# A change to a kernel

A Trainium2 kernel in raw Bass. Each change is traced through the code before it is run; then its result is given, and at the end why.

## The inputs

From the reference program:

~~~python
kernel_name = 'mk_recurrent_d1_jaxref_r8_135a6a'
_drawn_inputs = setup_inputs
def setup_inputs(seed: int=0):
    np.random.seed(seed)
    _w = jnp.asarray
    def _L0_attn_setup():
        import jax, jax.numpy as jnp
        import numpy as np
        NH = 16
        key = jax.random.key(seed)
        ks = jax.random.split(key, 5)
        B, T, D = (2, 256, 256)
        scale = 0.02
        return {'x': jax.random.normal(ks[0], (B, T, D), dtype=jnp.float32), 'Wq': jax.random.normal(ks[1], (D, D), dtype=jnp.float32) * scale, 'Wk': jax.random.normal(ks[2], (D, D), dtype=jnp.float32) * scale, 'Wv': jax.random.normal(ks[3], (D, D), dtype=jnp.float32) * scale, 'Wo': jax.random.normal(ks[4], (D, D), dtype=jnp.float32) * scale}
    _L0_attn_in = _L0_attn_setup()
    def _L0_ffn_setup():
        import jax, jax.numpy as jnp
        import numpy as np
        DIM = 256
        HID = 704
        ZERO_POINT = 128.0
        def _qlinear(x, wq, scale):
            W = (wq.astype(jnp.float32) - ZERO_POINT) * scale[:, None]
            return jnp.einsum('bsd,hd->bsh', x, W)
        key = jax.random.key(seed)
        ks = jax.random.split(key, 7)
        B, S = (4, 256)
        sg = jax.random.uniform(ks[1], (HID,)) * (0.02 / np.sqrt(DIM)) + 0.0001
        su = jax.random.uniform(ks[3], (HID,)) * (0.02 / np.sqrt(DIM)) + 0.0001
        sd = jax.random.uniform(ks[5], (DIM,)) * (0.02 / np.sqrt(HID)) + 0.0001
        return {'x': jax.random.normal(ks[0], (B, S, DIM), dtype=jnp.float32), 'wq_gate': jax.random.randint(ks[2], (HID, DIM), 0, 32, dtype=jnp.int32), 's_gate': sg, 'wq_up': jax.random.randint(ks[4], (HID, DIM), 0, 32, dtype=jnp.int32), 's_up': su, 'wq_down': jax.random.randint(ks[6], (DIM, HID), 0, 32, dtype=jnp.int32), 's_down': sd}
    _L0_ffn_in = _L0_ffn_setup()
    _d = {'L0_attn_x': _L0_attn_in['x'], 'L0_attn_Wq': _L0_attn_in['Wq'], 'L0_attn_Wk': _L0_attn_in['Wk'], 'L0_attn_Wv': _L0_attn_in['Wv'], 'L0_attn_Wo': _L0_attn_in['Wo'], 'L0_ffn_wq_gate': _L0_ffn_in['wq_gate'], 'L0_ffn_s_gate': _L0_ffn_in['s_gate'], 'L0_ffn_wq_up': _L0_ffn_in['wq_up'], 'L0_ffn_s_up': _L0_ffn_in['s_up'], 'L0_ffn_wq_down': _L0_ffn_in['wq_down'], 'L0_ffn_s_down': _L0_ffn_in['s_down']}
    _x0 = _d['L0_attn_x']
    _d['L0_attn_x'] = jax.random.normal(jax.random.fold_in(jax.random.key(seed), 1), (4, 512, 256), dtype=_x0.dtype)
    del _x0
    return _d
def setup_inputs(seed=0):
    import zlib
    import numpy as np
    out = dict(_drawn_inputs(seed))
    spreads = {}
    factors = {'L0_attn_Wq': 8.0,
     'L0_attn_Wk': 8.0,
     'L0_attn_Wv': 8.0,
     'L0_attn_Wo': 8.0,
     'L0_ffn_s_gate': 8.0,
     'L0_ffn_s_up': 8.0,
     'L0_ffn_s_down': 8.0}
    for name, (base, spread) in spreads.items():
        noise = np.random.default_rng([zlib.crc32(name.encode()), seed]).standard_normal(out[name].shape)
        drawn = base * np.exp(spread * noise) if base else spread * noise
        out[name] = jnp.asarray(drawn.astype(out[name].dtype))
    for name, factor in factors.items():
        out[name] = (out[name] * factor).astype(out[name].dtype)
    return out
~~~

## The kernel

This version passes the check below. Parts that the changes do not touch are left out, as marked.

~~~python
from contextlib import ExitStack
import concourse.bass as bass
from concourse import mybir
ALU = mybir.AluOpType
ACT = mybir.ActivationFunctionType
F32 = mybir.dt.float32
F32R = mybir.dt.float32r
BF16 = mybir.dt.bfloat16
I32 = mybir.dt.int32
P = 128
B, T, D = 4, 512, 256
NH, HD = 16, 16
HID = 704
KD = D // P
TT = T // P
HT = -(-HID // P)
HIDP = HT * P
GH = 4
NG = NH // GH
HH = NH // 2
UNITS = GH * TT
SLOTS = 10
RC = T // HD
ROWC = 3 * HD
# ... lines 25 to 28 left out
LOWEST = -3e38
MAGIC = float(0x5F3759DF)
NEWTON = 4
LN_STEPS = 2 * TT + 3 + 3 * NEWTON
# ... lines 33 to 39 stand in the diff
def slot_blocks(k):
    if k < GH:
# ... lines 42 to 48 left out
def build(nc, x, wqkvT, woT, wgT, wuT, wdT, sg, su, sd, out):
    with ExitStack() as ctx:
        def sb(name, shape, dt=F32):
            return ctx.enter_context(nc.sbuf_tensor(name, shape, dt))
        def sem(name):
            return ctx.enter_context(nc.semaphore(name))
        ps = ctx.enter_context(nc.psum_tensor("ps", [P, 8, 512], F32))
        qp = sb("qp", [P, NH, T], F32R)
        kp = sb("kp", [P, NH, T], F32R)
        pt = sb("pt", [P, SLOTS, T])
        vt = sb("vt", [P, TT, NH, HD + 1])
        xin = sb("xin", [P, TT, D])
        xh = sb("xh", [P, KD, T], F32R)
        xl = sb("xl", [P, KD, T], F32R)
        wh = sb("wh", [P, KD, 3 * D], F32R)
        wl = sb("wl", [P, KD, 3 * D], F32R)
# ... lines 65 to 68 left out
        wdh = sb("wdh", [P, HT, D], F32R)
        wdl = sb("wdl", [P, HT, D], F32R)
        hh = sb("hh", [P, HT, T], F32R)
        hl = sb("hl", [P, HT, T], F32R)
        xn = sb("xn", [P, TT, D])
        zbuf = sb("zbuf", [P, 3, T])
        zs = zbuf[:, 0, :]
        zc = zbuf[:, 1, :]
        lc = zbuf[:, 2, :]
        rl = sb("rl", [P, RC])
# ... lines 79 to 81 left out
        u = sb("u", [P, TT, D])
        fth = sb("fth", [P, D])
        tri = sb("tri", [P, T], BF16)
# ... lines 85 to 91 stand in the diff
        mv = sb("mv", [P, TT, 2])
        nw = sb("nw", [P, 4, TT])
        nwi = sb("nwi", [P, 2, TT], I32)
        sgt = sb("sgt", [P, 3, HT])
        hsg = sb("hsg", [P, HT])
        qk_dram = nc.dram_tensor("qk_scratch", [2, 2, HH, 2, HD, T], F32, kind="Internal").ap()
        z_dram = nc.dram_tensor("z_scratch", [NG, P, T], F32, kind="Internal").ap()
        rl_dram = nc.dram_tensor("rl_scratch", [2, HH, T], F32, kind="Internal").ap()
        zero_dram = nc.dram_tensor("zero_scratch", [2, HH, T], F32, kind="Internal").ap()
        x_loaded = sem("x_loaded")
# ... lines 102 to 108 stand in the diff
        l_loaded = [sem("l_loaded_a"), sem("l_loaded_b")]
        rl_stored = sem("rl_stored")
        z_loaded = [sem("z_loaded_a"), sem("z_loaded_b")]
        res_loaded, out_stored = sem("res_loaded"), sem("out_stored")
        consts, pool_step, gu_float, wd_float = map(sem, ("consts", "pool_step", "gu_float", "wd_float"))
        qp_zero, kp_zero, kp_ones, dve_const = map(sem, ("qp_zero", "kp_zero", "kp_ones", "dve_const"))
        hi_done, lo_done, sc_step = map(sem, ("hi_done", "lo_done", "sc_step"))
        ln_step, xn_done, xt_ready, xhi_done, xlo_done = map(
            sem, ("ln_step", "xn_done", "xt_ready", "xhi_done", "xlo_done"))
        qk_ready, qhi_done, qlo_done, v_ready, v_done = map(
            sem, ("qk_ready", "qhi_done", "qlo_done", "v_ready", "v_done"))
# ... lines 120 to 133 stand in the diff
        raw_o = flat[:, n_qkv:n_qkv + n_o]
        raw_gu = flat[:, n_qkv + n_o:n_qkv + n_o + n_gu]
# ... lines 136 to 141 stand in the diff
        @block.sync
        def _(sp):
            sp.dma_start(xin[:], x[0].rearrange("(i p) d -> p i d", p=P)).then_inc(x_loaded, 16)
# ... lines 145 to 152 left out
            sp.dma_start(sgt[:, 1, :], su).then_inc(sc_loaded, 16)
            sp.dma_start(sdb[:], sd.rearrange("(a d) -> a d", a=1).to_broadcast([P, D])).then_inc(sd_loaded, 16)
            sp.wait_ge(qp_zero, 1)
# ... lines 156 to 184 stand in the diff
                sp.wait_ge(rl_stored, 16 * (2 * b + half + 1))
                sp.dma_start(lc, rl_dram[half].rearrange("h (o n) -> h o n", o=1).to_broadcast([HH, HD, T])
                             ).then_inc(z_loaded[half], 16)
            def c_rows(b, g):
                sp.wait_ge(ct_copied, NG * b + g + 1)
                sp.dma_start(qp[ROWC:ROWC + 2, GH * g:GH * (g + 1), :].bitcast(F32),
                             ctr[:].bitcast(F32)).then_inc(c_loaded, 16)
            def store_out(b, p):
                sp.wait_ge(out_done, 2 * b + p + 1)
                sp.dma_start(out[b].rearrange("(i p) d -> p i d", p=P)[:, 2 * p:2 * p + 2, :],
# ... lines 195 to 201 stand in the diff
                    sp.dma_start(buf[again:again + HD, heads, :].bitcast(F32),
                                 qk_dram[w, half, :, 0].rearrange("h d n -> d h n")).then_inc(pack_loaded[half], 16)
# ... lines 204 to 236 stand in the diff
            sp.wait_ge(out_stored, 32 * B)
        @block.tensor
        def _(pe):
            def split3(dst, lh, ll, rh, rl, start, stop):
                nc.tensor.matmul(dst, lh, rh, start=start, stop=False)
                nc.tensor.matmul(dst, lh, rl, start=False, stop=False)
                return nc.tensor.matmul(dst, ll, rh, start=False, stop=stop)
# ... lines 244 to 271 stand in the diff
                        for k in range(KD):
                            rows = slice(i * P, (i + 1) * P)
                            dst = ps[:, ST0 + n, (i % 2) * D:(i % 2 + 1) * D]
                            last = split3(dst, xh[:, k, rows], xl[:, k, rows], wh[:, k, 2 * D:], wl[:, k, 2 * D:],
                                          k == 0, k == KD - 1)
                    last.then_inc(v_ready, 1)
            def gate_up(b, m, between=None):
                banks = (GA, GB) if m % 2 == 0 else (MI, BZ)
# ... lines 280 to 295 stand in the diff
                        if between and (w, k) != (1, 1):
                            between(2 * w + k)
                last.then_inc(gu_ready, 1)
                if between:
                    between(3)
            def maxima_slot(b, g, k):
                if k == 0 and g % 2 == 0:
                    pe.wait_ge(pack_loaded[g // 2], 16 * 5 * (b + 1))
# ... lines 304 to 322 stand in the diff
                                            kp[:, h, 0:w], start=True, stop=True)
# ... lines 324 to 336 stand in the diff
                        for k in range(2):
                            dst = ps[:, SM0 + n, (i % 2) * D:(i % 2 + 1) * D]
                            last = split3(dst, zh[:, k, rows], zl[:, k, rows], woh[:, k, :], wol[:, k, :],
                                          k == 0, k == 1)
                    last.then_inc(o_ready, 1)
# ... lines 342 to 357 left out
            def values(b, g, js, stage):
# ... lines 359 to 363 left out
                for j in js:
                    for a in range(GH):
                        k, c = SLOT_OF[a, j]
                        last = nc.tensor.matmul(ps[32 * a:32 * a + HD + 1, BZ, j * P:],
# ... lines 368 to 420 stand in the diff
            nc.scalar.copy(wh[:].rearrange("p k n -> p (k n)"), raw_qkv).then_inc(hi_done, 1)
            act_e.wait_ge(wo_loaded, 16)
            nc.scalar.copy(woh[:].rearrange("p k n -> p (k n)"), raw_o).then_inc(hi_done, 1)
            def split_gu_hi():
                for w in range(2):
                    act_e.wait_ge(gu_float, w + 1)
                    nc.scalar.copy(guh[:, w].rearrange("p k n -> p (k n)"),
                                   raw_gu[:, w * KD * HIDP:(w + 1) * KD * HIDP]).then_inc(hi_done, 1)
            def split_x(b):
                for k in range(KD):
                    act_e.wait_ge(xt_ready, KD * b + k + 1)
                    if k == 0 and not first(b):
# ... lines 433 to 474 stand in the diff
                if first(b):
                    act_e.wait_ge(wd_float, 1)
                    nc.scalar.copy(wdh[:].rearrange("p m n -> p (m n)"), raw_d).then_inc(hi_done, 1)
                    act_e.wait_ge(lo_done, 5)
                for g in range(NG):
                    for k in range(SLOTS):
                        act_e.wait_ge(st_ready, SLOTS * (NG * b + g) + k + 1)
                        if k in (0, 4, 8) and not (first(b) and g == 0):
# ... lines 483 to 502 stand in the diff
            pool.reg_mov(spare, 1)
            nc.gpsimd.memset(ident[:], 0.0).then_inc(pool_step, 1)
# ... lines 505 to 520 left out
            def split_z(b, half):
# ... lines 522 to 528 left out
                nc.gpsimd.tensor_tensor(zl[:, half, :], zc, zh[:, half, :].bitcast(F32),
# ... lines 530 to 537 stand in the diff
                    carry(pool, spare)
                    nc.gpsimd.tensor_scalar(hh[:, m, :], act[:, m % 2, :], 1.0, 1.0, ALU.mult, ALU.mult).then_inc(hhi_done, 1)
                    pool.wait_ge(hhi_done, HT * b + m + 1)
                    nc.gpsimd.tensor_tensor(hl[:, m, :], act[:, m % 2, :], hh[:, m, :].bitcast(F32),
                                            ALU.subtract).then_inc(hlo_done, 1)
                if first(b):
# ... lines 544 to 551 stand in the diff
                        step = (4, 3, 2)[k // GH]
                        diag = blocks[:, 0:4:step, :] if k >= GH else blocks[:, 0:1, :]
                        carry(pool, spare)
                        nc.gpsimd.affine_select(out=diag, in_=diag, compare_op=ALU.is_ge, fill=0.0, base=0,
# ... lines 556 to 570 stand in the diff
                s = [LN_STEPS * b]
                def step(ins, wait=True):
                    s[0] = s[0] + 1
                    ins.then_inc(ln_step, 1)
                    if wait:
# ... lines 576 to 582 stand in the diff
                for i in range(TT):
                    step(nc.vector.bn_aggr(mv[:, i, :], stats[:, i, :]), i == TT - 1)
# ... lines 585 to 595 left out
            def split_gu_lo():
                for w in range(2):
                    dve.wait_ge(hi_done, 3 + w)
                    nc.vector.tensor_tensor(gul[:, w].rearrange("p k n -> p (k n)"),
                                            raw_gu[:, w * KD * HIDP:(w + 1) * KD * HIDP],
                                            guh[:, w].rearrange("p k n -> p (k n)").bitcast(F32),
                                            ALU.subtract).then_inc(lo_done, 1)
            def invert_sums(b, half):
                if half or not first(b):
                    dve.wait_ge(zn_done, 2 * b + half)
                dve.wait_ge(l_loaded[half], 16 * (b + 1))
                nc.vector.reciprocal(rl[:], rl[:]).then_inc(rl_done, 1)
            def norm_z(b, half):
                dve.wait_ge(z_loaded[half], 48 * (b + 1))
                nc.vector.tensor_tensor(zc, zc, lc, ALU.mult).then_inc(zn_done, 1)
            def hidden(b, m):
                gbank, ubank = (GA, GB) if m % 2 == 0 else (MI, BZ)
                a = act[:, m % 2, :]
                n = HT * b + m + 1
                dve.wait_ge(tanh_done, n)
                nc.vector.scalar_tensor_tensor(a, a, 1.0, ps[:, gbank, :], ALU.add, ALU.mult).then_inc(gate_done, 1)
                dve.wait_ge(gate_done, n)
                nc.vector.scalar_tensor_tensor(a, ps[:, ubank, :], sgt[:, 2, m:m + 1], a,
                                               ALU.mult, ALU.mult).then_inc(h_done, 1)
# ... lines 620 to 631 left out
            def negate(b, g):
                n = NG * b + g + 1
# ... lines 634 to 648 stand in the diff
                    dve.wait_ge(o_ready, k)
# ... lines 650 to 656 left out
            def yield_wait(b, n):
                if n == 0:
                    if isinstance(b, int) and b == B - 1:
# ... lines 660 to 675 stand in the diff
                for k in range(KD):
# ... lines 677 to 726 stand in the diff
                                    ALU.subtract).then_inc(lo_done, 1)
            dve.wait_ge(hi_done, 2)
            nc.vector.tensor_tensor(wol[:].rearrange("p k n -> p (k n)"), raw_o,
                                    woh[:].rearrange("p k n -> p (k n)").bitcast(F32),
# ... lines 731 to 741 stand in the diff
def kernel(**inputs):
    import numpy as np
    import concourse.bacc as bacc
    from concourse.bass_utils import run_bass_kernel_spmd as run
# ... lines 746 to 752 stand in the diff
        "wuT": np.pad(a["ffn_wq_up"].T, ((0, 0), (0, pad))),
        "wdT": np.pad(a["ffn_wq_down"].T, ((0, pad), (0, 0))),
# ... lines 755 to 765 left out
~~~

## The check

Each version is built for the chip and then run in the instruction-level simulator with its race detector on. The run must end, and the outputs must be finite and agree with the reference within bounds. A version can fail by a data race, a semaphore race, a deadlock, NaN or inf, wrong values, a read of memory that it has not written, or a refusal by the build. The simulator fills memory that was never written with NaN and refuses most reads of bytes that still belong to an earlier tile. The race detector takes semaphore waits and drains, with what follows from them, as order. Queue order serves between TensorE's matmuls and transposes, except in the row-tile case below; on another engine it does not order a compute instruction's write after an earlier compute instruction's read, whatever the distance. It also counts as data races, when nothing orders them, two engines on one PSUM bank and 32-partition quadrant, reads included; two matmuls from different row tiles of one tiling mode into one bank and quadrant; and two Pool instructions in which different Q7 cores both read or both write the same 16 partitions, the cores being counted from each operand's start partition. A wait on an engine's compute instruction covers its earlier compute instructions. Most reads of SBUF or PSUM bytes last written under another tensor's name are refused, padding included.

## Change 1, to the kernel above

~~~diff
--- before.py
+++ after.py
@@ -33,7 +33,8 @@
 SM0, SM1, ST0, ST1, BZ, GA, GB, MI = range(8)
 MAX_RING = ((SM0, SM1, ST0, ST1), (SM0, SM1, GA))
 ST_RING = (GB, ST0, ST1)
-QK_BANKS = (MI, SM0, SM1, MI)
+QK_BANKS = (GA, SM0, GA, SM1)
+TILE_SLOTS = {m: [divmod(4 * (m - 1) + q, SLOTS) for q in range(4)] for m in range(1, HT)}
 def max_bank(g, k):
     ring = MAX_RING[g // 2]
     return ring[(SLOTS * g + k) % 4] if g < 2 else ring[k % 3]
@@ -85,7 +86,6 @@
         ident = sb("ident", [P, P])
         sdb = sb("sdb", [P, D])
         cn = sb("cn", [P, P])
-        cr = sb("cr", [P, UNITS], F32R)
         ctr = sb("ctr", [32, P], F32R)
         mx = sb("mx", [P, UNITS])
         stats = sb("stats", [P, TT, 6])
@@ -102,7 +102,7 @@
         wqkv_loaded, wo_loaded, gu_loaded, wd_loaded = map(
             sem, ("wqkv_loaded", "wo_loaded", "gu_loaded", "wd_loaded"))
         sc_loaded, sd_loaded, zero_stored = map(sem, ("sc_loaded", "sd_loaded", "zero_stored"))
-        qk_stored = [sem("qk_stored_a"), sem("qk_stored_b")]
+        qk_stored = [sem(f"qk_stored_{c}") for c in range(4)]
         pack_loaded = [sem("pack_loaded_a"), sem("pack_loaded_b")]
         c_loaded = sem("c_loaded")
         z_stored = sem("z_stored")
@@ -120,14 +120,14 @@
         gu_ready, tanh_done, gate_done, h_done, hhi_done, hlo_done = map(
             sem, ("gu_ready", "tanh_done", "gate_done", "h_done", "hhi_done", "hlo_done"))
         f_ready, f_done, fth_done, u_done = map(sem, ("f_ready", "f_done", "fth_done", "u_done"))
-        sm_ready, max_done, cr_done, cn_done, ct_ready, ct_copied = map(
-            sem, ("sm_ready", "max_done", "cr_done", "cn_done", "ct_ready", "ct_copied"))
+        sm_ready, max_done, cn_done, ct_ready, ct_copied = map(
+            sem, ("sm_ready", "max_done", "cn_done", "ct_ready", "ct_copied"))
         st_ready, exp_done, mask_done, pv_done, z_copied = map(
             sem, ("st_ready", "exp_done", "mask_done", "pv_done", "z_copied"))
         rl_done, zn_done, zhi_done, o_ready, o_used, out_done = map(
             sem, ("rl_done", "zn_done", "zhi_done", "o_ready", "o_used", "out_done"))
         zlo_done = [sem("zlo_done_a"), sem("zlo_done_b")]
-        stage = [pt[:, 2 * c:2 * c + 2, :] for c in range(4)]
+        stage = [act[:], xn[:].rearrange("p i d -> p (i d)").rearrange("p (s n) -> p s n", s=2)] * 2
         flat = pt[:].rearrange("p s n -> p (s n)")
         n_qkv, n_o, n_gu = KD * 3 * D, KD * D, 2 * KD * HIDP
         raw_qkv = flat[:, 0:n_qkv]
@@ -136,6 +136,8 @@
         raw_d = zbuf[:].rearrange("p a n -> p (a n)")
         def first(b):
             return isinstance(b, int) and b == 0
+        def last(b):
+            return isinstance(b, int) and b == B - 1
         def carry(engine, register):
             engine.reg_alu(register, register, 1, ALU.bitwise_or)
         block = ctx.enter_context(nc.Block())
@@ -156,29 +158,30 @@
             sp.dma_start(zero_dram, qp[64:66, 0:HH, :].bitcast(F32)).then_inc(zero_stored, 16)
             sp.wait_ge(kp_zero, 1)
             sp.wait_ge(dve_const, 1)
-            sp.dma_start(kp[ROWC:ROWC + 2, :, :].bitcast(F32), act[0:HD, :, :]).then_inc(kp_ones, 16)
+            sp.dma_start(kp[ROWC:ROWC + 2, :, :].bitcast(F32), u[0:HD, :, :]).then_inc(kp_ones, 16)
             sp.dma_start(raw_d.bitcast(I32).rearrange("p (m n) -> p m n", m=HT),
                          wdT.rearrange("(m p) n -> p m n", p=P)).then_inc(wd_loaded, 16)
             sp.wait_ge(zero_stored, 16)
             sp.wait_ge(kp_ones, 16)
-            def z_trip(b, g):
-                half, part = g // 2, 64 * (g % 2)
+            def store_z(b, g):
                 sp.wait_ge(z_copied, NG * b + g + 1)
                 sp.dma_start(z_dram[g], zs).then_inc(z_stored, 16)
                 sp.wait_ge(z_stored, 16 * (NG * b + g + 1))
+            def load_z(b, g):
+                half, part = g // 2, 64 * (g % 2)
                 if g == 0 and not first(b):
                     sp.wait_ge(zlo_done[1], b)
                 if g == 2:
                     sp.wait_ge(zlo_done[0], b + 1)
                 rows = z_dram[g].rearrange("(a r) n -> a r n", a=GH)
                 sp.dma_start(zbuf[part:part + 64, 1, :], rows[:, 0:HD, :]).then_inc(z_loaded[half], 16)
-                if g % 2 == 1:
-                    if g == 3:
-                        sp.wait_ge(rl_stored, 16 * (2 * b + 1))
-                    elif not first(b):
-                        sp.wait_ge(rl_stored, 32 * b)
-                    sums = z_dram[g - 1:g + 1].rearrange("g (a r) (d c) -> (g a) r d c", a=GH, c=RC)
-                    sp.dma_start(rl[:], sums[:, HD, :, :]).then_inc(l_loaded[half], 16)
+            def load_sums(b, half):
+                if half == 1:
+                    sp.wait_ge(rl_stored, 16 * (2 * b + 1))
+                elif not first(b):
+                    sp.wait_ge(rl_stored, 32 * b)
+                sums = z_dram[2 * half:2 * half + 2].rearrange("g (a r) (d c) -> (g a) r d c", a=GH, c=RC)
+                sp.dma_start(rl[:], sums[:, HD, :, :]).then_inc(l_loaded[half], 16)
             def rl_trip(b, half):
                 sp.wait_ge(rl_done, 2 * b + half + 1)
                 sp.dma_start(rl_dram[half], rl[:]).then_inc(rl_stored, 16)
@@ -195,7 +198,10 @@
                              xin[:, 2 * p:2 * p + 2, :]).then_inc(out_stored, 16)
             def stack(b, half):
                 heads = slice(HH * half, HH * (half + 1))
-                sp.wait_ge(qk_stored[half], 64 * (b + 1))
+                if not first(b):
+                    sp.wait_ge(st_ready, NG * SLOTS * b - (0 if half else 2 * SLOTS))
+                for c in (2 * half, 2 * half + 1):
+                    sp.wait_ge(qk_stored[c], 32 * (b + 1))
                 for w, buf, both, again in ((0, qp, 0, 2 * HD), (1, kp, HD, 0)):
                     sp.dma_start(buf[both:both + 2 * HD, heads, :].bitcast(F32),
                                  qk_dram[w, half].rearrange("h s d n -> (s d) h n")).then_inc(pack_loaded[half], 16)
@@ -204,33 +210,46 @@
                 sp.dma_start(qp[ROWC:ROWC + 2, heads, :].bitcast(F32), zero_dram).then_inc(pack_loaded[half], 16)
             def batch(b):
                 if not first(b):
-                    sp.wait_ge(st_ready, NG * SLOTS * b)
-                stack(b, 0)
-                if not first(b):
-                    rl_trip(b - 1, 1)
+                    store_z(b - 1, 3)
+                    load_sums(b - 1, 1)
                 stack(b, 1)
                 if not first(b):
-                    sp.wait_ge(xn_done, TT * (b + 1))
-                    sp.dma_start(xin[:], x[b - 1].rearrange("(i p) d -> p i d", p=P)).then_inc(res_loaded, 16)
+                    load_z(b - 1, 2)
+                    load_z(b - 1, 3)
+                    rl_trip(b - 1, 1)
                 c_rows(b, 0)
-                if not first(b):
-                    store_out(b - 1, 0)
-                    store_out(b - 1, 1)
-                c_rows(b, 1)
                 if first(b):
                     sp.wait_ge(xn_done, TT)
                 else:
+                    store_out(b - 1, 0)
+                    store_out(b - 1, 1)
                     sp.wait_ge(out_stored, 32 * b)
-                sp.dma_start(xin[:], x[b + 1].rearrange("(i p) d -> p i d", p=P)).then_inc(x_loaded, 16)
-                for g in range(NG):
-                    if g + 2 < NG:
-                        c_rows(b, g + 2)
-                    if g == 2:
-                        rl_trip(b, 0)
-                    z_trip(b, g)
+                sp.dma_start(xin[:], x[B - 1 if last(b) else b + 1].rearrange("(i p) d -> p i d", p=P)
+                             ).then_inc(x_loaded, 16)
+                c_rows(b, 1)
+                c_rows(b, 2)
+                store_z(b, 0)
+                load_z(b, 0)
+                c_rows(b, 3)
+                store_z(b, 1)
+                load_z(b, 1)
+                load_sums(b, 0)
+                if not last(b):
+                    sp.wait_ge(xn_done, TT * (b + 2))
+                    sp.dma_start(xin[:], x[b].rearrange("(i p) d -> p i d", p=P)).then_inc(res_loaded, 16)
+                rl_trip(b, 0)
+                store_z(b, 2)
+                if not last(b):
+                    stack(b + 1, 0)
+            stack(0, 0)
             batch(0)
-            with sp.Fori(1, B) as b:
+            with sp.Fori(1, B - 1) as b:
                 batch(b)
+            batch(B - 1)
+            store_z(B - 1, 3)
+            load_sums(B - 1, 1)
+            load_z(B - 1, 2)
+            load_z(B - 1, 3)
             rl_trip(B - 1, 1)
             store_out(B - 1, 0)
             store_out(B - 1, 1)
@@ -244,28 +263,25 @@
             def transpose_x(b):
                 pe.wait_ge(xn_done, TT * (b + 1))
                 if not first(b):
-                    pe.wait_ge(ct_copied, NG * b)
+                    pe.wait_ge(max_done, NG * SLOTS * b)
                 for k in range(KD):
                     for i in range(TT):
                         last = nc.tensor.transpose(ps[:, SM0 + k, i * P:(i + 1) * P],
                                                    xn[:, i, k * P:(k + 1) * P], ident[:])
                     last.then_inc(xt_ready, 1)
-            def project_qk(b):
-                pe.wait_ge(xlo_done, KD * (b + 1))
-                if first(b):
-                    pe.wait_ge(hi_done, 1)
-                    pe.wait_ge(lo_done, 1)
-                for c, bank in enumerate(QK_BANKS):
-                    half, which = c // 2, c % 2
-                    if c == 0 and not first(b):
-                        pe.wait_ge(f_done, TT * b)
-                    if c == 3:
-                        pe.wait_ge(qlo_done, 4 * b + 1)
-                    col = which * D + half * P
-                    for k in range(KD):
-                        last = split3(ps[:, bank, :], wh[:, k, col:col + P], wl[:, k, col:col + P],
-                                      xh[:, k, :], xl[:, k, :], k == 0, k == KD - 1)
-                    last.then_inc(qk_ready, 1)
+            def project_qk(b, c):
+                if c == 0:
+                    pe.wait_ge(xlo_done, KD * (b + 1))
+                    if first(b):
+                        pe.wait_ge(hi_done, 1)
+                        pe.wait_ge(lo_done, 1)
+                if c == 2:
+                    pe.wait_ge(qlo_done, 4 * b + 1)
+                col = (c % 2) * D + (c // 2) * P
+                for k in range(KD):
+                    mm = split3(ps[:, QK_BANKS[c], :], wh[:, k, col:col + P], wl[:, k, col:col + P],
+                                xh[:, k, :], xl[:, k, :], k == 0, k == KD - 1)
+                mm.then_inc(qk_ready, 1)
             def project_v(b):
                 for n in range(2):
                     for i in (2 * n, 2 * n + 1):
@@ -280,16 +296,20 @@
                 if m == 0 and first(b):
                     pe.wait_ge(hi_done, 4)
                     pe.wait_ge(lo_done, 4)
-                if m == 0 and not first(b):
-                    pe.wait_ge(exp_done, NG * SLOTS * b)
-                if m == 1:
-                    pe.wait_ge(qlo_done, 4 * b + 4)
-                    if not first(b):
-                        pe.wait_ge(z_copied, NG * b)
+                if m == 0:
+                    pe.wait_ge(qlo_done, 4 * b + 3)
+                if m == 1 and not first(b):
+                    pe.wait_ge(f_done, TT * b)
                 if m >= 2:
                     pe.wait_ge(h_done, HT * b + m - 1)
                 cols = slice(m * P, (m + 1) * P)
                 for w in range(2):
+                    if w == 1 and m == 0 and not first(b):
+                        pe.wait_ge(exp_done, NG * SLOTS * b)
+                    if w == 1 and m == 1 and not first(b):
+                        pe.wait_ge(z_copied, NG * b)
+                    if w == 1 and m == HT - 1:
+                        pe.wait_ge(ct_copied, NG * b + 1)
                     for k in range(KD):
                         last = split3(ps[:, banks[w], :], guh[:, w, k, cols], gul[:, w, k, cols],
                                       xh[:, k, :], xl[:, k, :], k == 0, k == KD - 1)
@@ -304,19 +324,21 @@
                 if k == 0 and first(b) and g == 0:
                     pe.wait_ge(kp_ones, 16)
                 n = SLOTS * g + k
-                if g == 0 and k == 0:
-                    pe.wait_ge(qlo_done, 4 * b + 3)
+                if g == 0 and k == 1:
+                    pe.wait_ge(qlo_done, 4 * b + 4)
                 if g == 0 and k == 2:
                     pe.wait_ge(v_done, 2 * b + 2)
-                if g > 0 and k == 0:
-                    pe.wait_ge(ct_copied, NG * b + g)
-                if g == 1 and k == 2 and not first(b):
-                    pe.wait_ge(o_used, 2 * b)
+                if g == 1 and k in (6, 7) and not first(b):
+                    pe.wait_ge(o_used, 2 * (b - 1) + k - 5)
                 if g == 2 and k == 2:
                     pe.wait_ge(h_done, HT * b + 5)
                 depth = len(MAX_RING[g // 2])
-                if k >= depth:
+                if g < 2 and n >= depth:
                     pe.wait_ge(max_done, NG * SLOTS * b + n - depth + 1)
+                if g >= 2 and (g, k) != (2, 2):
+                    before = {0: (g - 1, 6 if g == 2 else 9), 1: (g - 1, 7 if g == 2 else 7), 2: (g - 1, 8)}
+                    pg, pk = before[k] if k < depth else (g, k - depth)
+                    pe.wait_ge(max_done, NG * SLOTS * b + SLOTS * pg + pk + 1)
                 for a, i, c in max_blocks(k):
                     h, w = GH * g + a, (i + 1) * P
                     last = nc.tensor.matmul(ps[:, max_bank(g, k), c:c + w], qp[:, h, i * P:(i + 1) * P],
@@ -324,13 +346,17 @@
                 last.then_inc(sm_ready, 1)
             def transpose_c(b, g):
                 pe.wait_ge(cn_done, 2 * (NG * b + g + 1))
-                nc.tensor.transpose(ps[:, SM0, 0:P], cn[:], ident[:]).then_inc(ct_ready, 1)
-            def project_out(b):
+                if g < 2:
+                    pe.wait_ge(h_done, HT * b + (4 if g == 0 else HT))
+                else:
+                    pe.wait_ge(f_done, TT * b + g - 1)
+                dst = ps[:, BZ, 0:P] if g == 0 else ps[:, MI, 0:P]
+                nc.tensor.transpose(dst, cn[:], ident[:]).then_inc(ct_ready, 1)
+            def project_out(b, over_maxima=True):
                 for half in range(2):
                     pe.wait_ge(zlo_done[half], b + 1)
-                pe.wait_ge(ct_copied, NG * (b + 1) + 1)
-                out_tiles()
-            def out_tiles():
+                if over_maxima:
+                    pe.wait_ge(max_done, NG * SLOTS * (b + 1) + 14)
                 for n in range(2):
                     for i in (2 * n, 2 * n + 1):
                         rows = slice(i * P, (i + 1) * P)
@@ -368,53 +394,65 @@
                                                 vt[:, j, GH * g + a, :], pt[:, k, c:c + T - j * P],
                                                 start=(j == 0), stop=(j == 2))
                 last.then_inc(pv_done, 1)
-            def project_down(b, i):
-                if i == 0:
+            def project_down(b, i, ms):
+                if ms[0] == 0 and i == 0:
                     pe.wait_ge(hlo_done, HT * (b + 1))
                     if first(b):
                         pe.wait_ge(hi_done, 5)
                         pe.wait_ge(lo_done, 5)
-                else:
+                elif ms[0] == 0:
                     pe.wait_ge(f_done, TT * b + i)
+                if ms[0] == 0 and i + 1 < NG:
+                    pe.wait_ge(ct_copied, NG * b + i + 2)
                 rows = slice(i * P, (i + 1) * P)
-                for m in range(HT):
-                    last = split3(ps[:, MI, 0:D], hh[:, m, rows], hl[:, m, rows], wdh[:, m, :], wdl[:, m, :],
-                                  m == 0, m == HT - 1)
-                last.then_inc(f_ready, 1)
+                for m in ms:
+                    mm = split3(ps[:, MI, 0:D], hh[:, m, rows], hl[:, m, rows], wdh[:, m, :], wdl[:, m, :],
+                                m == 0, m == HT - 1)
+                if ms[-1] == HT - 1:
+                    mm.then_inc(f_ready, 1)
             def batch(b):
-                project_qk(b)
-                gate_up(b, 0)
+                def last_values(q):
+                    if q == 0:
+                        values(b - 1, 3, (1, 3), 1)
+                    if q == 1:
+                        values(b - 1, 3, (2,), 2)
+                gate_up(b, 0, None if first(b) else last_values)
                 project_v(b)
-                gate_up(b, 1)
-                for g in (0, 1):
-                    for r in range(2):
-                        gate_up(b, 2 + 2 * g + r, lambda q: [
-                            maxima_slot(b, g, 5 * r + k) for k in ((0,), (1,), (2,), (3, 4))[q]])
-                    transpose_c(b, g)
-                    if g == 0 and not first(b):
-                        project_out(b - 1)
+                for m in range(1, HT):
+                    gate_up(b, m, lambda q: maxima_slot(b, *TILE_SLOTS[m][q]))
+                    if m == HT - 2:
+                        if not first(b):
+                            project_out(b - 1)
+                        transpose_c(b, 0)
                 for g in range(NG):
                     for k in range(SLOTS):
                         scores_slot(b, g, k)
                         if g + 2 < NG:
                             maxima_slot(b, g + 2, k)
-                        if k == 8:
-                            values(b, g, (0,), 0)
-                    if g + 2 < NG:
-                        transpose_c(b, g + 2)
-                    if g == NG - 1:
+                        if g and k == 1:
+                            values(b, g - 1, (1, 3), 1)
+                        if k == 2 and g + 1 < NG:
+                            transpose_c(b, g + 1)
+                        if k >= 4:
+                            project_down(b, g, (k - 4,))
+                        if g and k == 4:
+                            values(b, g - 1, (2,), 2)
+                        if not last(b) and g == 3 and k in (2, 4, 6, 8):
+                            project_qk(b + 1, k // 2 - 1)
+                    values(b, g, (0,), 0)
+                    if g == 2 and not last(b):
                         transpose_x(b + 1)
-                    values(b, g, (1, 3), 1)
-                    project_down(b, g)
-                    values(b, g, (2,), 2)
             pe.wait_ge(consts, 2)
             transpose_x(0)
+            for c in range(4):
+                project_qk(0, c)
             batch(0)
-            with pe.Fori(1, B) as b:
+            with pe.Fori(1, B - 1) as b:
                 batch(b)
-            for half in range(2):
-                pe.wait_ge(zlo_done[half], B)
-            out_tiles()
+            batch(B - 1)
+            values(B - 1, 3, (1, 3), 1)
+            values(B - 1, 3, (2,), 2)
+            project_out(B - 1, over_maxima=False)
         @block.scalar
         def _(act_e):
             act_e.wait_ge(wqkv_loaded, 16)
@@ -433,42 +471,59 @@
                         act_e.wait_ge(v_ready, 2 * b)
                         act_e.wait_ge(gu_ready, HT * b)
                     nc.scalar.copy(xh[:, k, :], ps[:, SM0 + k, :]).then_inc(xhi_done, 1)
+            def chunk_hi(b, c):
+                act_e.wait_ge(qk_ready, 4 * b + c + 1)
+                if c < 2 and not first(b):
+                    act_e.wait_ge(pack_loaded[0], 80 * b)
+                    act_e.wait_ge(pack_loaded[1], 80 * b)
+                if c == 0 and not first(b):
+                    act_e.wait_ge(hlo_done, HT * b)
+                if c == 1:
+                    act_e.wait_ge(xt_ready, KD * (b + 1))
+                if c >= 2:
+                    act_e.wait_ge(qk_stored[c - 2], 32 * (b + 1))
+                nc.scalar.copy(stage[c][:, 0, :].bitcast(F32R), ps[:, QK_BANKS[c], :]).then_inc(qhi_done, 1)
             def store_qk(b, c):
-                half, which = c // 2, c % 2
                 act_e.wait_ge(qlo_done, 4 * b + c + 1)
                 for s in range(2):
-                    act_e.dma_start(qk_dram[which, half, :, s],
-                                    stage[c][:, s, :]).then_inc(qk_stored[half], 16)
+                    act_e.dma_start(qk_dram[c % 2, c // 2, :, s], stage[c][:, s, :]).then_inc(qk_stored[c], 16)
+            def copy_c(b, g):
+                n = NG * b + g + 1
+                act_e.wait_ge(ct_ready, n)
+                if g or not first(b):
+                    act_e.wait_ge(c_loaded, 16 * (n - 1))
+                src = ps[0:32, BZ, 0:P] if g == 0 else ps[0:32, MI, 0:P]
+                nc.scalar.copy(ctr[:], src).then_inc(ct_copied, 1)
+            def copy_z(b, g):
+                act_e.wait_ge(pv_done, 3 * (NG * b + g + 1))
+                if g or not first(b):
+                    act_e.wait_ge(z_stored, 16 * (NG * b + g))
+                nc.scalar.copy(zs, ps[:, BZ, :]).then_inc(z_copied, 1)
+            def ffn_tanh(b, i):
+                act_e.wait_ge(f_done, TT * b + i + 1)
+                if i or not first(b):
+                    act_e.wait_ge(u_done, TT * b + i)
+                nc.scalar.activation(fth[:], u[:, i, :], ACT.Tanh, scale=0.5).then_inc(fth_done, 1)
             def batch(b):
-                for c, bank in enumerate(QK_BANKS):
-                    act_e.wait_ge(qk_ready, 4 * b + c + 1)
-                    if c == 0 and not first(b):
-                        act_e.wait_ge(pv_done, 3 * NG * b)
-                        act_e.wait_ge(pack_loaded[0], 80 * b)
-                        act_e.wait_ge(pack_loaded[1], 80 * b)
-                    if first(b) and c == 2:
-                        split_gu_hi()
-                    if first(b):
-                        act_e.wait_ge(lo_done, 2 if c < 2 else 4)
-                    nc.scalar.copy(stage[c][:, 0, :].bitcast(F32R), ps[:, bank, :]).then_inc(qhi_done, 1)
-                    if c:
-                        store_qk(b, c - 1)
-                store_qk(b, 3)
+                if not first(b):
+                    ffn_tanh(b - 1, TT - 1)
+                    copy_z(b - 1, NG - 1)
                 for m in range(HT):
                     if m == 1:
                         for n in range(2):
                             act_e.wait_ge(v_ready, 2 * b + n + 1)
-                            if n == 0 and not first(b):
-                                act_e.wait_ge(pv_done, 3 * NG * b)
                             nc.scalar.copy(vt[:, 2 * n:2 * n + 2, :, 0:HD],
                                            ps[:, ST0 + n, :].rearrange("p (i h d) -> p i h d", i=2, d=HD)
                                            ).then_inc(v_done, 1)
+                    if m == HT - 1:
+                        copy_c(b, 0)
                     act_e.wait_ge(gu_ready, HT * b + m + 1)
-                    if m >= 2 or not first(b):
+                    if m >= 2:
                         act_e.wait_ge(hlo_done, HT * b + m - 1)
+                    if m == 0:
+                        act_e.wait_ge(qk_stored[2], 32 * (b + 1))
                     if m == 0 and first(b):
                         act_e.wait_ge(sc_step, 1)
-                        act_e.wait_ge(kp_ones, 16)
                     gbank = GA if m % 2 == 0 else MI
                     nc.scalar.activation(act[:, m % 2, :], ps[:, gbank, :], ACT.Tanh,
                                          scale=hsg[:, m:m + 1]).then_inc(tanh_done, 1)
@@ -483,20 +538,35 @@
                             act_e.wait_ge(pv_done, 3 * (NG * b + g) - 2 + k // 4)
                         nc.scalar.activation(pt[:, k, :], ps[:, ST_RING[(SLOTS * g + k) % 3], :], ACT.Exp,
                                              scale=SCALE).then_inc(exp_done, 1)
-                    if g == NG - 1:
-                        split_x(b + 1)
-                    act_e.wait_ge(f_done, TT * b + g + 1)
-                    if g or not first(b):
-                        act_e.wait_ge(u_done, TT * b + g)
-                    nc.scalar.activation(fth[:], u[:, g, :], ACT.Tanh, scale=0.5).then_inc(fth_done, 1)
-                    act_e.wait_ge(pv_done, 3 * (NG * b + g + 1))
-                    if g or not first(b):
-                        act_e.wait_ge(z_stored, 16 * (NG * b + g))
-                    nc.scalar.copy(zs, ps[:, BZ, :]).then_inc(z_copied, 1)
+                        if k == 1 and g:
+                            ffn_tanh(b, g - 1)
+                        if k == 2 and g + 1 < NG:
+                            copy_c(b, g + 1)
+                        if k == 6 and g:
+                            copy_z(b, g - 1)
+                        if g == 3 and not last(b):
+                            if k == 0:
+                                split_x(b + 1)
+                            if k in (3, 5, 7, 9):
+                                chunk_hi(b + 1, (k - 3) // 2)
+                            if k in (5, 7, 9):
+                                store_qk(b + 1, (k - 5) // 2)
+                if not last(b):
+                    store_qk(b + 1, 3)
             split_x(0)
+            for c in range(4):
+                if c == 2:
+                    split_gu_hi()
+                chunk_hi(0, c)
+                if c:
+                    store_qk(0, c - 1)
+            store_qk(0, 3)
             batch(0)
-            with act_e.Fori(1, B) as b:
+            with act_e.Fori(1, B - 1) as b:
                 batch(b)
+            batch(B - 1)
+            ffn_tanh(B - 1, TT - 1)
+            copy_z(B - 1, NG - 1)
         @block.gpsimd
         def _(pool):
             spare = pool.alloc_register("pool_spare")
@@ -530,8 +600,8 @@
                                         ALU.subtract).then_inc(zlo_done[half], 1)
             def batch(b):
                 for m in range(HT):
-                    if m == 2 and not first(b):
-                        split_z(b - 1, 1)
+                    if m in (0, 4) and not first(b):
+                        split_z(b - 1, m // 4)
                     pool.wait_ge(h_done, HT * b + m + 1)
                     if m == 0 and not first(b):
                         pool.wait_ge(f_ready, TT * b)
@@ -544,8 +614,6 @@
                     pool.wait_ge(wd_loaded, 16)
                     nc.gpsimd.tensor_scalar(raw_d, raw_d.bitcast(I32), -ZERO_POINT, 1.0, ALU.add, ALU.mult).then_inc(wd_float, 1)
                 for g in range(NG):
-                    if g == 3:
-                        split_z(b, 0)
                     for k in range(SLOTS):
                         pool.wait_ge(exp_done, SLOTS * (NG * b + g) + k + 1)
                         blocks = pt[:, k, :].rearrange("p (a c) -> p a c", c=P)
@@ -556,15 +624,17 @@
                                                 pattern=[[0, diag.shape[1]], [1, P]],
                                                 channel_multiplier=-1).then_inc(mask_done, 1)
             batch(0)
-            with pool.Fori(1, B) as b:
+            with pool.Fori(1, B - 1) as b:
                 batch(b)
+            batch(B - 1)
+            split_z(B - 1, 0)
             split_z(B - 1, 1)
             pool.wait_ge(consts, spare)
         @block.vector
         def _(dve):
             spare = dve.alloc_register("dve_spare")
             dve.reg_mov(spare, 1)
-            nc.vector.memset(act[0:HD, :, :], 1.0).then_inc(dve_const, 1)
+            nc.vector.memset(u[0:HD, :, :], 1.0).then_inc(dve_const, 1)
             nc.vector.memset(vt[:, :, :, HD:HD + 1], 1.0).then_inc(dve_const, 1)
             nc.vector.memset(cn[:], 0.0).then_inc(dve_const, 1)
             def newton(b):
@@ -576,7 +646,7 @@
                         dve.wait_ge(ln_step, s[0])
                 dve.wait_ge(x_loaded, 16 * (b + 1))
                 if not first(b):
-                    dve.wait_ge(xt_ready, KD * b)
+                    dve.wait_ge(qk_stored[3], 32 * b)
                 for i in range(TT):
                     step(nc.vector.bn_stats(stats[:, i, :], xin[:, i, :]), i == TT - 1)
                 carry(dve, spare)
@@ -634,15 +704,10 @@
                 dve.wait_ge(max_done, SLOTS * n)
                 if g or not first(b):
                     dve.wait_ge(ct_ready, n - 1)
-                nc.vector.tensor_scalar(cr[:], mx[:], -1.0, None, ALU.mult).then_inc(cr_done, 1)
-                dve.wait_ge(cr_done, n)
-                nc.vector.tensor_copy(cn[:, 0:UNITS], cr[:].bitcast(F32)).then_inc(cn_done, 1)
-                nc.vector.scalar_tensor_tensor(cn[:, UNITS:2 * UNITS], mx[:], -1.0, cr[:].bitcast(F32),
+                nc.vector.tensor_scalar(cn[:, 0:UNITS].bitcast(F32R), mx[:], -1.0, None, ALU.mult).then_inc(cn_done, 1)
+                dve.wait_ge(cn_done, 2 * n - 1)
+                nc.vector.scalar_tensor_tensor(cn[:, UNITS:2 * UNITS], mx[:], -1.0, cn[:, 0:UNITS],
                                                ALU.mult, ALU.subtract).then_inc(cn_done, 1)
-                dve.wait_ge(ct_ready, n)
-                if g or not first(b):
-                    dve.wait_ge(c_loaded, 16 * (n - 1))
-                nc.vector.tensor_copy(ctr[:], ps[0:32, SM0, 0:P]).then_inc(ct_copied, 1)
             def finish(b):
                 for n in range(2):
                     k = 2 * b + n + 1
@@ -660,16 +725,17 @@
                         dve.wait_ge(x_loaded, 16 * (B + 1))
                     else:
                         dve.wait_ge(res_loaded, 16 * (b + 1))
-            def ffn_out(b, i):
-                n = TT * b + i + 1
-                dve.wait_ge(f_ready, n)
+            def scale_f(b, i):
+                dve.wait_ge(f_ready, TT * b + i + 1)
                 if i == 0:
                     if first(b):
                         dve.wait_ge(sd_loaded, 16)
+                        dve.wait_ge(kp_ones, 16)
                     else:
                         dve.wait_ge(out_done, 2 * b)
                 nc.vector.tensor_tensor(u[:, i, :], ps[:, MI, 0:D], sdb[:], ALU.mult).then_inc(f_done, 1)
-                dve.wait_ge(fth_done, n)
+            def gate_f(b, i):
+                dve.wait_ge(fth_done, TT * b + i + 1)
                 nc.vector.scalar_tensor_tensor(u[:, i, :], fth[:], 1.0, u[:, i, :],
                                                ALU.add, ALU.mult).then_inc(u_done, 1)
             def split_x(b):
@@ -677,50 +743,55 @@
                     dve.wait_ge(xhi_done, KD * b + k + 1)
                     nc.vector.tensor_tensor(xl[:, k, :], ps[:, SM0 + k, :], xh[:, k, :].bitcast(F32),
                                             ALU.subtract).then_inc(xlo_done, 1)
+            def chunk_lo(b, c):
+                dve.wait_ge(qhi_done, 4 * b + c + 1)
+                nc.vector.tensor_tensor(stage[c][:, 1, :].bitcast(F32R), ps[:, QK_BANKS[c], :], stage[c][:, 0, :],
+                                        ALU.subtract).then_inc(qlo_done, 1)
             def batch(b):
-                for c, bank in enumerate(QK_BANKS):
-                    if first(b) and c == 2:
-                        split_gu_lo()
-                    dve.wait_ge(qhi_done, 4 * b + c + 1)
-                    nc.vector.tensor_tensor(stage[c][:, 1, :].bitcast(F32R), ps[:, bank, :], stage[c][:, 0, :],
-                                            ALU.subtract).then_inc(qlo_done, 1)
-                if first(b):
-                    dve.wait_ge(sc_loaded, 32)
-                    nc.vector.tensor_scalar(hsg[:], sgt[:, 0, :], 0.5, None, ALU.mult).then_inc(sc_step, 1)
-                    dve.wait_ge(sc_step, 1)
-                    nc.vector.tensor_tensor(sgt[:, 2, :], hsg[:], sgt[:, 1, :], ALU.mult).then_inc(sc_step, 1)
-                    dve.wait_ge(sc_step, 2)
                 if not first(b):
-                    invert_sums(b - 1, 1)
+                    scale_f(b - 1, TT - 1)
+                    gate_f(b - 1, TT - 1)
+                    norm_z(b - 1, 0)
                 hidden(b, 0)
-                hidden(b, 1)
-                if not first(b):
-                    norm_z(b - 1, 1)
-                for g in (0, 1):
-                    for r in range(2):
-                        for k in range(5 * r, 5 * r + 5):
-                            maxima(b, g, k)
-                        hidden(b, 2 + 2 * g + r)
-                    negate(b, g)
-                    if g == 0 and not first(b):
-                        finish(b - 1)
+                for m in range(1, HT):
+                    for g, k in TILE_SLOTS[m]:
+                        maxima(b, g, k)
+                        if (g, k) == (0, SLOTS - 1):
+                            negate(b, 0)
+                    hidden(b, m)
+                    if not first(b):
+                        if m == 1:
+                            invert_sums(b - 1, 1)
+                        if m == 3:
+                            norm_z(b - 1, 1)
+                        if m == 4:
+                            finish(b - 1)
+                negate(b, 1)
                 if first(b):
                     dve.wait_ge(hi_done, 5)
                     nc.vector.tensor_tensor(wdl[:].rearrange("p m n -> p (m n)"), raw_d,
                                             wdh[:].rearrange("p m n -> p (m n)").bitcast(F32),
                                             ALU.subtract).then_inc(lo_done, 1)
                 for g in range(NG):
+                    for k in range(SLOTS):
+                        if g + 2 < NG:
+                            maxima(b, g + 2, k)
+                        if g and k == 0:
+                            scale_f(b, g - 1)
+                        if g and k == 3:
+                            gate_f(b, g - 1)
                     if g + 2 < NG:
-                        for k in range(SLOTS):
-                            maxima(b, g + 2, k)
                         negate(b, g + 2)
-                    if g == 2:
+                    if g == 2 and not last(b):
                         newton(b + 1)
-                        invert_sums(b, 0)
-                    if g == 3:
-                        norm_z(b, 0)
-                        split_x(b + 1)
-                    ffn_out(b, g)
+                if not last(b):
+                    split_x(b + 1)
+                    chunk_lo(b + 1, 0)
+                    chunk_lo(b + 1, 1)
+                    chunk_lo(b + 1, 2)
+                invert_sums(b, 0)
+                if not last(b):
+                    chunk_lo(b + 1, 3)
             dve.wait_ge(hi_done, 1)
             nc.vector.tensor_tensor(wl[:].rearrange("p k n -> p (k n)"), raw_qkv,
                                     wh[:].rearrange("p k n -> p (k n)").bitcast(F32),
@@ -731,11 +802,24 @@
                                     ALU.subtract).then_inc(lo_done, 1)
             newton(0)
             split_x(0)
+            for c in range(4):
+                if c == 2:
+                    split_gu_lo()
+                chunk_lo(0, c)
+            dve.wait_ge(sc_loaded, 32)
+            nc.vector.tensor_scalar(hsg[:], sgt[:, 0, :], 0.5, None, ALU.mult).then_inc(sc_step, 1)
+            dve.wait_ge(sc_step, 1)
+            nc.vector.tensor_tensor(sgt[:, 2, :], hsg[:], sgt[:, 1, :], ALU.mult).then_inc(sc_step, 1)
+            dve.wait_ge(sc_step, 2)
             dve.wait_ge(dve_const, 3)
             batch(0)
-            with dve.Fori(1, B) as b:
+            with dve.Fori(1, B - 1) as b:
                 batch(b)
             dve.wait_ge(consts, spare)
+            batch(B - 1)
+            scale_f(B - 1, TT - 1)
+            gate_f(B - 1, TT - 1)
+            norm_z(B - 1, 0)
             invert_sums(B - 1, 1)
             norm_z(B - 1, 1)
             finish(B - 1)
@@ -746,7 +830,7 @@
     a = {k.replace("L0_", ""): np.asarray(v) for k, v in inputs.items()}
     pad = HIDP - HID
     arrays = {
-        "x": np.ascontiguousarray(np.concatenate([a["attn_x"], a["attn_x"][B - 1:]])),
+        "x": a["attn_x"],
         "wqkvT": np.ascontiguousarray(np.concatenate([a["attn_Wq"], a["attn_Wk"], a["attn_Wv"]]).T),
         "woT": np.ascontiguousarray(a["attn_Wo"].T),
         "wgT": np.pad(a["ffn_wq_gate"].T, ((0, 0), (0, pad))),
~~~

### Trace

1. Hunks in order.
- `QK_BANKS` becomes GA, SM0, GA, SM1, and `TILE_SLOTS` maps gate/up tiles 1..5 to maxima slots 0..19.
- `cr` goes. `qk_stored` becomes four semaphores, `cr_done` goes, and `stage` aliases `act` and `xn`.
- SP: z trips are split into store, load and sums; `stack(b+1,0)` moves to the end of a batch; x loads are rearranged.
- PE: `project_qk` for the next batch runs during g=3. `gate_up`, `maxima_slot`, `transpose_c` (BZ/MI), `project_out` and `project_down` get new waits.
- ACT: `chunk_hi`, `copy_c`, `copy_z` and `ffn_tanh` are interleaved with the exponentials.
- Pool: `split_z` moves to m=0 and m=4.
- DVE: `negate` loses the ctr copy; `scale_f`, `gate_f` and `chunk_lo` are new. `x` loses its padded copy.

2. Does the staging in `act` and `xn` collide? `act`: chunk 0 waits `hlo_done, HT * b`, so Pool has read the old hidden tiles. Chunk 2 waits `qk_stored[0]` at 32*(b+1), which is two 16-counts. The tanh at m=0 waits `qk_stored[2]`. `xn`: chunk 1 waits `xt_ready`, chunk 3 waits `qk_stored[1]`, and `newton` waits `qk_stored[3], 32 * b`. DVE's low half follows `qhi_done`, issued behind those ACT waits. Both aliases are ordered.

3. QK banks. Chunk 0 writes GA in g=3 after `transpose_x` waited for all `max_done` of the batch. SM0 and SM1 are rewritten only after `xlo_done, KD * (b + 1)`. Chunk 2 reuses GA after `qlo_done, 4 * b + 1`. `gate_up` m=0 takes GA at `4 * b + 3`; slot 1 takes SM1 at `4 * b + 4`. These close on printed waits.

4. `act`-engine and SP progress for b=1. SP starts with `store_z(0,3)`, waiting for `z_copied` 4. ACT gives it at the start of batch 1, once `last_values` in `gate_up(1,0)` brings `pv_done` to 12. `load_z(0,2)` waits `zlo_done[0]` 1, which Pool gives at m=0 after `norm_z(0,0)`. `norm_z(0,0)` needs `z_loaded[0]` 48: two loads and `rl_trip(0,0)`, all issued in batch 0. Then `rl_trip(0,1)` needs `invert_sums(0,1)` after hidden 1, and `norm_z(0,1)` follows hidden 3. Pool splits half 1 before its m=4, so `project_out(0)` after tile 4 can proceed. No cycle appears.

5. End of a batch: `rl_trip(b,0)` waits for `invert_sums(b,0)`, placed after `chunk_lo(b+1,2)`. That needs ACT chunk 2 at k=7. ACT at k=6 needs `z_stored` for group 1, stored before `rl_trip`, so it is not blocked. `stack(b+1,0)` waits `st_ready` 40(b+1)-20, that is, groups 0 and 1 done with heads 0..7. The last batch omits it.

6. Counts on x: one first load plus B loads gives `x_loaded` 16*(B+1), which the last residual wait asks for. `x[B - 1 if last(b) else b + 1]` stays inside B rows. `res_loaded` gets 16 per non-last batch. The name `last` is shadowed only inside helpers that do not call it; `project_qk` and `project_down` use `mm`.

7. Maxima rings. Slot n≥4 waits for n-4. `project_out` takes SM0/SM1 after 14 maxima, so slots 12 and 13 have been read. Slots 16 and 17 wait `o_used` +1 and +2. For g=2, k=0,1 wait for (1,6),(1,7), and k=2 waits for `h_done` 5. For g=3 the predecessors are (2,9),(2,7),(2,8), which match k%3. Correct.

8. C transposes. Group 0 goes to BZ after `h_done` 4 (tile 3), and tile 5's second half waits `ct_copied` 1. Groups 1..3 go to MI after tile 5 or `f_done`, and `project_down` waits `ct_copied` i+2. DVE raises `cn_done` for group g+1 before PE needs it. Closed. `tensor_scalar` writing an F32R bitcast in SBUF is an ordinary 4-byte write.

9. What did the removed tail of `negate` order? Previously DVE waited `ct_ready, n` after the `cn` writes; the transpose had waited `cn_done` for both of them. PE's `if g > 0 and k == 0: pe.wait_ge(ct_copied, ...)` gave the same order again. Both are gone. Now `negate(b,0)` ends with `scalar_tensor_tensor(cn[:, UNITS:2 * UNITS], mx[:], ...)`, and the only inner wait, `cn_done, 2 * n - 1`, covers the tensor_scalar, not this second read of `mx`.

10. Next on DVE, in tile m=3: slot 9 is (0,9), `negate(b,0)`, then slot 10, `maxima(b,1,0)`, producing group 1's entries in the one `mx` of 16 columns. Does its input prove the read finished? PE's slot 10 waits only `max_done` up to slot 6. `transpose_c(b,0)`, the first PE wait on `cn_done`, comes after tile 4. So `sm_ready` for slot 10 does not depend on `cn_done` 2.

11. The same holds for `negate(b,1)` before `maxima(b,2,0)`, and `negate(b,2)` before `maxima(b,3,0)`: PE waits for `cn_done` of those groups only at k=2 of a later loop. The check does not order a DVE compute instruction's write after an earlier DVE compute instruction's read by queue, and the Trainium skill's Vector page also asks for semaphores between dependent DVE instructions. The body of `maxima` is left out, so a wait on `cn_done` there cannot be excluded; nothing printed supplies one.

12. A related place: the old PE passed `cn_done` for group 1 before `scores_slot(b,0,0)`, covering GB, ST0 and ST1 readers. The new PE passes `h_done` 4 and slot-16 maxima there, not `cn_done` for group 1. The waits of `scores_slot` are left out, so this stays undecided.

13. Weighing: deadlock, counts and staging close. The first open fault is the write of `mx` by `maxima(0,1,0)` after an uncovered read in `negate(0,0)`, present on every schedule as printed. Forecast: a data race, with real doubt because `maxima` is not visible.

Verdict before the run: it fails with a data race (chance of passing: 42 in 100).

### Result

The version passed the check.

## Why change 1 passed

A near version failed with a data race:

~~~text
PsumBankConflict: PSUM bank conflict (core 0): Activation READ(ps) and the earlier PE WRITE(ps) both use PSUM bank 7, partitions 0-31, and nothing orders them: the earlier instruction is PE instruction #184 and engine Activation is only synchronized with PE instructions through #170.
Prior Instruction I-570 :  PE Matmult out=[dt.float32@ps_set+3584:[[4096, 128], [1, 256]]] in=[dt.float32r@wdh_set+256:[[1536, 128], [1, 256]], dt.float32r@hl_set+512:[[3072, 128], [1, 128]]] start_tensor_calc=False stop_tensor_calc=False tile_size=(128, 128) tile_position=(0, 0) 
[cut]
~~~

From that version to this one:

~~~diff
--- before.py
+++ after.py
@@ -35,5 +35,4 @@
 ST_RING = (GB, ST0, ST1)
 QK_BANKS = (GA, SM0, GA, SM1)
-CT = slice(2 * P, 3 * P)
 TILE_SLOTS = {m: [divmod(4 * (m - 1) + q, SLOTS) for q in range(4)] for m in range(1, HT)}
 def max_bank(g, k):
@@ -350,5 +349,7 @@
                 if g < 2:
                     pe.wait_ge(h_done, HT * b + (4 if g == 0 else HT))
-                dst = ps[:, BZ, 0:P] if g == 0 else ps[:, MI, CT]
+                else:
+                    pe.wait_ge(f_done, TT * b + g - 1)
+                dst = ps[:, BZ, 0:P] if g == 0 else ps[:, MI, 0:P]
                 nc.tensor.transpose(dst, cn[:], ident[:]).then_inc(ct_ready, 1)
             def project_out(b, over_maxima=True):
@@ -402,4 +403,6 @@
                 elif ms[0] == 0:
                     pe.wait_ge(f_done, TT * b + i)
+                if ms[0] == 0 and i + 1 < NG:
+                    pe.wait_ge(ct_copied, NG * b + i + 2)
                 rows = slice(i * P, (i + 1) * P)
                 for m in ms:
@@ -429,5 +432,5 @@
                         if g and k == 1:
                             values(b, g - 1, (1, 3), 1)
-                        if k == 3 and g + 1 < NG:
+                        if k == 2 and g + 1 < NG:
                             transpose_c(b, g + 1)
                         if k >= 4:
@@ -490,5 +493,5 @@
                 if g or not first(b):
                     act_e.wait_ge(c_loaded, 16 * (n - 1))
-                src = ps[0:32, BZ, 0:P] if g == 0 else ps[0:32, MI, CT]
+                src = ps[0:32, BZ, 0:P] if g == 0 else ps[0:32, MI, 0:P]
                 nc.scalar.copy(ctr[:], src).then_inc(ct_copied, 1)
             def copy_z(b, g):
@@ -536,8 +539,8 @@
                         nc.scalar.activation(pt[:, k, :], ps[:, ST_RING[(SLOTS * g + k) % 3], :], ACT.Exp,
                                              scale=SCALE).then_inc(exp_done, 1)
-                        if k == 3 and g + 1 < NG:
+                        if k == 1 and g:
+                            ffn_tanh(b, g - 1)
+                        if k == 2 and g + 1 < NG:
                             copy_c(b, g + 1)
-                        if k == 2 and g:
-                            ffn_tanh(b, g - 1)
                         if k == 6 and g:
                             copy_z(b, g - 1)
~~~

The sharpest place is bank 7, `MI`, during the score loops. There `project_down` accumulates in columns 0:D, PE writes the transpose of `cn`, and ACT's `copy_c` reads it into `ctr`.

The near version put the transpose in other columns of the same bank, `ps[:, MI, CT]`, with no wait between that copy and `project_down`. Its message names an Activation read of bank 7 and PE #184, with ACT synchronized only through #170. By its operands (`wdh` offset 256, `hl` offset 512, 256 columns of output), #184 is the third product for m=1, i=0. The read is likely `copy_c(b, 1)`. Disjoint columns do not help: the PSUM page and the check's statement both count bank and quadrant.

Here `pe.wait_ge(ct_copied, NG * b + i + 2)` stands before m=0. For b=0, i=0 it asks for 2, the copies of groups 0 and 1, so ACT has left the bank before accumulation starts. The other direction is `pe.wait_ge(f_done, TT * b + g - 1)`: for group 2 it asks for 1, so DVE has read row tile 0 before the transpose overwrites columns 0:P. Group 1 waits for `h_done` at HT.

On a chip the near version's overlap could raise `PSUM_COLLISION` and corrupt data; not run.

The trace in hindsight. Step 13 went wrong, building on steps 10 and 11. It took `maxima(0,1,0)` to write `mx` with nothing ordering it after the last read in `negate(0,0)`, and called that race present on every schedule as printed. The PE recount of step 10 is right: slot 10 waits for seven maxima, slots 0 to 6, and `transpose_c(b, 0)` comes after tile 4. But the body of `maxima` is not printed, as step 11 admits, so the printed lines could only leave the question open. The pass shows the order exists; a wait inside `maxima` is likely, not shown.

Step 11 also stretched the Vector page: its measured hazard is a same-engine read after a write, while this is a write after a read. The rule that serves is the check's own statement.

Step 8 had the deciding `ct_copied` and `f_done` waits right, but in one line, without naming the ACT read against the PE write in one bank. Step 12 rightly stayed undecided, but its "slot-16 maxima" is loose: PE's last printed `max_done` wait before `scores_slot(b,0,0)`, at slot 19, asks for 16 maxima, slots 0 to 15.

To carry over. When a transpose result shares a PSUM bank with an accumulating matmul, check for a wait from the copy to the first matmul and from the accumulator's reader back to the next transpose; separate columns do not replace either. Leave open a race that hinges on an unprinted body.
